# A change to a kernel

A Trainium2 kernel in raw Bass. Each change is traced through the code before it is run; then its result is given, and at the end why.

## The inputs

From the reference program:

~~~python
kernel_name = 'mk_seq_preln_d1_jaxref_r8_1b1e2f'
_drawn_inputs = setup_inputs
def setup_inputs(seed: int=0):
    np.random.seed(seed)
    _w = jnp.asarray
    def _L0_attn_setup():
        import jax, jax.numpy as jnp
        import numpy as np
        B, T, D = (2, 256, 128)
        H = 16
        HD = D // H
        key = jax.random.key(seed)
        ks = jax.random.split(key, 6)
        s = D ** (-0.5)
        x = jax.random.normal(ks[0], (B, T, D), dtype=jnp.float32)
        Wq = jax.random.normal(ks[1], (D, D), dtype=jnp.float32) * s
        Wk = jax.random.normal(ks[2], (D, D), dtype=jnp.float32) * s
        Wv = jax.random.normal(ks[3], (D, D), dtype=jnp.float32) * s
        Wo = jax.random.normal(ks[4], (D, D), dtype=jnp.float32) * s
        bo = jnp.zeros((D,), dtype=jnp.float32)
        return {'x': x, 'Wq': Wq, 'Wk': Wk, 'Wv': Wv, 'Wo': Wo, 'bo': bo}
    _L0_attn_in = _L0_attn_setup()
    def _L0_ffn_setup():
        import jax, jax.numpy as jnp
        import numpy as np
        TEMPERATURE = 1.0
        TOPK = 2
        key = jax.random.key(seed)
        ks = jax.random.split(key, 6)
        S, B, H, F, E = (256, 4, 128, 512, 8)
        x = jax.random.normal(ks[0], (S, B, H), dtype=jnp.float32)
        gate_w = jax.random.normal(ks[1], (E, H), dtype=jnp.float32) * (1.0 / np.sqrt(H))
        w1 = jax.random.normal(ks[2], (E, H, F), dtype=jnp.float32) * (1.0 / np.sqrt(H))
        b1 = jnp.zeros((E, F), dtype=jnp.float32)
        w2 = jax.random.normal(ks[3], (E, F, H), dtype=jnp.float32) * (1.0 / np.sqrt(F))
        b2 = jnp.zeros((E, H), dtype=jnp.float32)
        return {'x': x, 'gate_w': gate_w, 'w1': w1, 'b1': b1, 'w2': w2, 'b2': b2}
    _L0_ffn_in = _L0_ffn_setup()
    _d = {'L0_attn_x': _L0_attn_in['x'], 'L0_attn_Wq': _L0_attn_in['Wq'], 'L0_attn_Wk': _L0_attn_in['Wk'], 'L0_attn_Wv': _L0_attn_in['Wv'], 'L0_attn_Wo': _L0_attn_in['Wo'], 'L0_attn_bo': _L0_attn_in['bo'], 'L0_ffn_gate_w': _L0_ffn_in['gate_w'], 'L0_ffn_w1': _L0_ffn_in['w1'], 'L0_ffn_b1': _L0_ffn_in['b1'], 'L0_ffn_w2': _L0_ffn_in['w2'], 'L0_ffn_b2': _L0_ffn_in['b2']}
    _x0 = _d['L0_attn_x']
    _d['L0_attn_x'] = jax.random.normal(jax.random.fold_in(jax.random.key(seed), 1), (8, 512, 128), dtype=_x0.dtype)
    del _x0
    return _d
def setup_inputs(seed=0):
    import zlib
    import numpy as np
    out = dict(_drawn_inputs(seed))
    spreads = {'L0_attn_bo': (0.0, 0.1), 'L0_ffn_b1': (0.0, 0.274), 'L0_ffn_b2': (0.0, 0.1)}
    factors = {}
    for name, (base, spread) in spreads.items():
        noise = np.random.default_rng([zlib.crc32(name.encode()), seed]).standard_normal(out[name].shape)
        drawn = base * np.exp(spread * noise) if base else spread * noise
        out[name] = jnp.asarray(drawn.astype(out[name].dtype))
    for name, factor in factors.items():
        out[name] = (out[name] * factor).astype(out[name].dtype)
    return out
~~~

## The kernel

This version passes the check below. Parts that the changes do not touch are left out, as marked.

~~~python
from contextlib import ExitStack
import concourse.bass as bass
from concourse import mybir
F32 = mybir.dt.float32
BF16 = mybir.dt.bfloat16
U32 = mybir.dt.uint32
I32 = mybir.dt.int32
ALU = mybir.AluOpType
ACT = mybir.ActivationFunctionType
AX_X = mybir.AxisListType.X
P = 128
BATCH, T, D = 8, 512, 128
HEADS = 16
HD = D // HEADS
CH = T // P
TILES = BATCH * CH
GROUPS = 4
GH = HEADS // GROUPS
# ... lines 19 to 26 left out
SCALE = float(HD) ** -0.5
EPS = 1e-5
# ... lines 29 to 42 stand in the diff
YROWS = TILES * P * TOPK
# ... lines 44 to 66 stand in the diff
    return len(range(n, end, Y_RING))
RING = 3
# ... lines 69 to 85 left out
def at_least(eng, sem, n):
    if not isinstance(n, int) or n > 0:
        eng.wait_ge(sem, n)
# ... lines 89 to 101 left out
def layer(nc, x, wq, wk, wv, wo, bo, gate_w, w1, b1, w2, b2, out):
    with ExitStack() as ctx:
        def sb(name, shape, dt=F32):
            return ctx.enter_context(nc.sbuf_tensor(name, shape, dt))
        def ps(name, shape):
            return ctx.enter_context(nc.psum_tensor(name, shape, F32))
        def sem(name):
            return ctx.enter_context(nc.semaphore(name))
        def sems(name, n):
            return [sem(f"{name}{i}") for i in range(n)]
        x_all = sb("x_all", [P, TILES, D])
        stats = sb("stats", [P, TILES, 6])
# ... lines 114 to 132 left out
        pad_row = sb("pad_row", [P, XW])
# ... lines 134 to 153 left out
        b1T = sb("b1T", [P, E * FC])
# ... lines 155 to 169 stand in the diff
        rstd2 = sb("rstd2", [P, TILES])
        offset2 = sb("offset2", [P, TILES])
        lg = sb("lg", [P, TILES, E + 1])
        rmax, best2 = sb("rmax", [P, CH]), sb("best2", [P, CH])
        oh = sb("oh", [P, TOPK, CH, E])
        rest, rt, pos = (sb(n, [P, CH, E]) for n in ("rest", "rt", "pos"))
        prod = sb("prod", [P, TOPK, CH, E])
        dstf = sb("dstf", [P, TOPK, CH])
# ... lines 178 to 188 stand in the diff
        packed = sb("packed", [P, ROUNDS])
        turns = sb("turns", [P, ROUNDS], I32)
        token2i = sb("token2i", [P, TILES + 1], I32)
        xs_t = sb("xs_t", [P, ROUND, XW])
# ... lines 193 to 196 left out
        y_t = Os[:, 0, :].rearrange("p (n d) -> p n d", n=Y_RING)
# ... lines 198 to 205 stand in the diff
        psS = ps("psS", [P, RING, 512])
        psT = ps("psT", [P, RING, 512])
        psO = ps("psO", [P, 512])
# ... lines 209 to 214 stand in the diff
        slots_set, rows_cleared = sem("slots_set"), sem("rows_cleared")
        ln = sem("ln")
        var_done, std_done = sem("var_done"), sem("std_done")
        xn_ready, xT_ready, xT_copied = sems("xn_ready", 2), sems("xT_ready", 2), sems("xT_copied", 2)
        qkv_ready, first_parts, q_rest, rests, second_parts, v_copied = (
            sems(n, 2) for n in ("qkv_ready", "first_parts", "q_rest", "rests", "second_parts", "v_copied"))
        qsplit_done, ksplit_done = sems("qsplit_done", 2), sems("ksplit_done", 2)
        q_stored, k_stored = sems("q_stored", 2), sems("k_stored", 2)
# ... lines 223 to 228 left out
        prob_ready, prob_done, masked = sems("prob_ready", RING), sems("prob_done", RING), sem("masked")
        pv_first, pv_done = sem("pv_first"), sem("pv_done")
        heads_copied, headsT_ready, rsum_done, normed = (sem(n) for n in ("heads_copied", "headsT_ready", "rsum_done", "normed"))
        attnT_ready, attnT_copied, o_ready, x2_done = (sem(n) for n in ("attnT_ready", "attnT_copied", "o_ready", "x2_done"))
        gate_padded = sem("gate_padded")
        out_done, pool_turn, sp_turn = sem("out_done"), sem("pool_turn"), sem("sp_turn")
        moe_in, smallT, smallT_copied = sem("moe_in"), sem("smallT"), sem("smallT_copied")
# ... lines 236 to 248 stand in the diff
            sem(n) for n in ("xs_turned", "xsT_copied", "w1_copied", "h_ready", "relu_act", "relu_dve", "y_ready", "y_copied"))
        y_scattered = sems("y_scattered", Y_RING)
        QK_LOADS = 2 * PARTS * 16
        Q_STORES, K_STORES = GROUPS * 16, 16
# ... lines 253 to 263 stand in the diff
        def _(sp):
            x_v = x.rearrange("b (c p) d -> b p c d", p=P)
            sp.dma_start(x_all[:, 0:CH, :], x_v[0]).then_inc(x_in[0], 16)
            for dst, src in ((wq_sb, wq), (wk_sb, wk), (wv_sb, wv)):
                sp.dma_start(dst[:, :], src).then_inc(w_in, 16)
# ... lines 269 to 303 left out
            for u in range(2):
                sp.wait_ge(q_stored[u], Q_STORES * BATCH // 2)
# ... lines 306 to 317 stand in the diff
                             shiftT[:, g % 2, :].unsqueeze(1).to_broadcast([SHIFTS, GH, T])).then_inc(shift_loaded[g], 16)
            def step(b, g, last):
# ... lines 320 to 322 left out
                if g == 0:
                    sp.dma_start(w1_sb[:, bass.ds(b, 1), :].rearrange("p a f -> p (a f)"), w1[b]).then_inc(moe_in, 16)
# ... lines 325 to 331 left out
            load_shift(0, 0)
# ... lines 333 to 350 stand in the diff
                rows = token_y[b * CH * P * TOPK:(b + 1) * CH * P * TOPK, :].rearrange("(t p k) d -> p t (k d)", p=P, k=TOPK)
                sp.dma_start(yg[b].rearrange("p t k d -> p t (k d)"), rows).then_inc(results_loaded[b], 16)
            o_v = out.rearrange("b (c p) d -> b p c d", p=P)
            def store_out(b):
                sp.wait_ge(combined, (b + 1) * CH)
# ... lines 356 to 358 left out
            stored = 0
# ... lines 360 to 373 stand in the diff
            sp.wait_ge(out_done, 16 * BATCH)
        @block.gpsimd
        def _(pool):
# ... lines 377 to 383 left out
            for m in (identf, identb):
                pool.affine_select(out=m[:, :], in_=m[:, :], compare_op=ALU.not_equal, fill=1.0, base=0,
                                   pattern=[[-1, P]], channel_multiplier=1).then_inc(consts, 1)
            pool.affine_select(out=mask_qk[:, :], in_=mask_qk[:, :], compare_op=ALU.is_ge, fill=NEG, base=0,
                               pattern=[[-1, P]], channel_multiplier=1).then_inc(consts, 1)
            for i in range(PARTS):
                pool.affine_select(out=own[:, :], in_=own[:, :], compare_op=ALU.not_equal, fill=1.0,
                                   base=-(SHIFT0 + i * GH), pattern=[[-1, GH]], channel_multiplier=1)\
# ... lines 392 to 396 left out
            pool.memset(Vs[:, :, :, :, :], 0.0).then_inc(const_step, 1)
# ... lines 398 to 403 stand in the diff
            pool.memset(onesb[:, :], 1.0).then_inc(sort_consts, 1)
            pool.memset(ones_e[:, :], 1.0).then_inc(sort_consts, 1)
            pool.wait_ge(const_step, 10)
# ... lines 407 to 415 stand in the diff
                pool.tensor_tensor(kparts[:, u, 2, :], krest[:, u, :], kparts[:, u, 1, :], ALU.subtract)\
# ... lines 417 to 434 left out
            def mask(s, i):
# ... lines 436 to 439 left out
                first = c0 // apart * apart
                square = PT[:, first:first + GH * apart].rearrange("p (h n) -> p h n", h=GH)[:, :, c0 - first:c0 - first + P]
                pool.affine_select(out=square, in_=square, compare_op=ALU.is_ge, fill=0.0, base=0,
                                   pattern=[[0, GH], [1, P]], channel_multiplier=-1).then_inc(masked, 1)
            def split_shift(s, g):
# ... lines 445 to 457 left out
                pool.tensor_tensor(nparts[:, par, :, 2, :], nrest[:, par, :, :], nparts[:, par, :, 1, :], ALU.subtract)\
                    .then_inc(shift_split[par], 1)
            def scatter(b, number):
# ... lines 461 to 476 stand in the diff
                if not (last and g >= 2):
                    split_shift(s + 2, (g + 2) % GROUPS)
# ... lines 479 to 490 stand in the diff
                load_v(0, g)
# ... lines 492 to 498 left out
            def store_y(i):
                pool.wait_ge(y_copied, i + 1)
                pool.indirect_dma_start(
                    out=token_y, out_offset=bass.IndirectOffsetOnAxis(ap=y_row[:, i % (2 * Y_RING):i % (2 * Y_RING) + 1], axis=0),
                    in_=y_t[:, i % Y_RING, :], in_offset=None, bounds_check=YROWS - 1, oob_is_err=False)\
                    .then_inc(y_scattered[i % Y_RING], 16)
# ... lines 505 to 511 stand in the diff
            for g in range(GROUPS // 2):
                act.activation(Ks[96:128, g, :, :], own[96:128, :].unsqueeze(2).to_broadcast([32, GH, T]), ACT.Copy)\
                    .then_inc(slots_set, 1)
            def root(t0, t1, n):
                act.wait_ge(var_done, n)
                act.activation(rstd[:, t0:t1], lnt[:, 3, t0:t1], ACT.Sqrt).then_inc(std_done, 1)
# ... lines 518 to 549 left out
            def exps(s, n):
# ... lines 551 to 567 left out
            def copy_attention(b, bank):
# ... lines 569 to 571 left out
            def copy_rows(b, bank):
# ... lines 573 to 575 left out
            def normalise(b, c):
                t = b * CH + c
# ... lines 578 to 588 stand in the diff
                exps(s, 1)
                if not (first and g == 0):
# ... lines 591 to 623 left out
            act.wait_ge(routed, 1)
# ... lines 625 to 629 left out
            relu(0, expert_of(0, 0))
# ... lines 631 to 637 stand in the diff
                if i + 3 < NSLOTS:
                    copy_xs(i + 3)
# ... lines 640 to 653 stand in the diff
                pe.wait_ge(xn_ready[u], pair + 1)
                at_least(pe, xT_copied[u], pair)
# ... lines 656 to 676 left out
            for u in range(2):
                pe.wait_ge(v_copied[u], BATCH // 2)
# ... lines 679 to 685 stand in the diff
            def scores(s, b, g, a):
                bank, turn = score_turn(s, a)
                at_least(pe, scores_used[bank], turn)
# ... lines 689 to 738 left out
            def project(b, bank):
# ... lines 740 to 749 left out
            def logits(b, bank):
# ... lines 751 to 755 left out
            def count_rows(b, bank):
                pe.wait_ge(picks_done, b + 1)
                pe.matmul(bank[:, 0:CH * E], tri[:, :], picks[:, :, :].rearrange("p c e -> p (c e)"), start=True, stop=False)
                for c in range(CH - 1):
                    later = CH - 1 - c
                    pe.matmul(bank[:, (c + 1) * E:CH * E].rearrange("p (c e) -> p c e", e=E), onesb[:, :],
                              picks[:, c:c + 1, :].to_broadcast([P, later, E]), start=False, stop=(later == 1))
                for c in range(CH):
                    last = pe.matmul(bank[:, CH * E:(CH + 1) * E], onesb[:, :], picks[:, c, :], start=(c == 0), stop=(c == CH - 1))
                last.then_inc(ranks_ready, 1)
# ... lines 766 to 867 left out
            pe.wait_ge(routed, 1)
            turn_xs(0)
            turn_xs(1)
# ... lines 871 to 877 stand in the diff
                contract(i, expert_of(i, i))
# ... lines 879 to 892 stand in the diff
                if i == TAIL["logits"]:
                    logits(BATCH - 1, late)
                if i == TAIL["count7"]:
                    pe.wait_ge(logits_kept, BATCH)
                    count_rows(BATCH - 1, late)
        @block.vector
        def _(dve):
            links = [0]
            def link(ins):
                links[0] += 1
                ins.then_inc(ln, 1)
                dve.wait_ge(ln, links[0])
# ... lines 905 to 964 left out
            over_pairs(dve, body)
# ... lines 966 to 972 stand in the diff
            dve.tensor_copy(pad_row[:, TOKEN:BEST], token2i[:, TILES:]).then_inc(tokens_set, 1)
# ... lines 974 to 985 left out
            def norm(s, b, g, bank):
# ... lines 987 to 992 left out
                dst = attn[:, :, g * 32:(g + 1) * 32].rearrange("p j (h d) -> p j h d", h=GH)
# ... lines 994 to 1020 left out
            def refine_roots(b, n, part):
                y = guess2[:, :].bitcast(F32)
                if part == 0:
                    if n == 0:
                        dve.wait_ge(guess_step, (b + 1) * 4)
                    at_least(dve, root_step, (b * 3 + n) * 3)
                    dve.tensor_tensor(square2[:, :], y, y, ALU.mult).then_inc(root_step, 1)
                if part == 1:
                    dve.wait_ge(root_step, (b * 3 + n) * 3 + 1)
                    dve.tensor_tensor(near2[:, :], square2[:, :], half2[:, :], ALU.mult).then_inc(root_step, 1)
                if part == 2:
                    dve.wait_ge(root_step, (b * 3 + n) * 3 + 2)
                    dst = rstd2[:, b * CH:(b + 1) * CH] if n == 2 else y
                    dve.scalar_tensor_tensor(dst, near2[:, :], 1.5, y, ALU.add, ALU.mult).then_inc(root_step, 1)
            def offset_roots(b):
                tiles = slice(b * CH, (b + 1) * CH)
# ... lines 1037 to 1039 left out
            def wide(v, n=E):
                return v.unsqueeze(2).to_broadcast([P, v.shape[1], n])
            def across(v, n=CH):
                return v.unsqueeze(1).to_broadcast([P, n, v.shape[1]])
            def keep_logits(b, bank):
                scores = lg[:, b * CH:(b + 1) * CH, 0:E]
# ... lines 1046 to 1050 left out
            def best_expert(b, part):
                scores, best = lg[:, b * CH:(b + 1) * CH, 0:E], xn2[:, b * CH:(b + 1) * CH, BEST]
# ... lines 1053 to 1060 left out
            def second_expert(b, part):
                scores, second = lg[:, b * CH:(b + 1) * CH, 0:E], lg[:, b * CH:(b + 1) * CH, E]
# ... lines 1063 to 1072 left out
                if part == 3:
                    dve.tensor_tensor(rt[:, :, :], rt[:, :, :], across(back), ALU.mult).then_inc(second_step, 1)
                if part == 4:
                    dve.tensor_reduce(best2[:, :], rt[:, :, :], AX_X, ALU.min).then_inc(second_step, 1)
                if part == 5:
                    dve.tensor_tensor(oh[:, 1, :, :], across(back), wide(best2[:, :]), ALU.is_equal).then_inc(second_step, 1)
                if part == 6:
# ... lines 1080 to 1086 stand in the diff
                dve.wait_ge(ranks_kept, b + 1)
            def place_rows(b, part):
                if part == 0:
                    dve.tensor_tensor(prod[:, :, :, :], oh[:, :, :, :],
                                      pos[:, :, :].unsqueeze(1).to_broadcast([P, TOPK, CH, E]), ALU.mult).then_inc(place_step, 1)
                if part == 1:
                    dve.wait_ge(place_step, b * 2 + 1)
                    dve.tensor_reduce(dstf[:, :, :], prod[:, :, :, :], AX_X, ALU.add).then_inc(place_step, 1)
# ... lines 1095 to 1119 stand in the diff
                words = packed[:, r0:r1]
                link(dve.scalar_tensor_tensor(words, digit[-1], float(E), digit[-2], ALU.mult, ALU.add))
# ... lines 1122 to 1133 stand in the diff
                more = not (last and g >= 2)
                for a in range(NSCORE):
# ... lines 1136 to 1159 left out
                    if g == 2 and not first and a < 5:
                        for n in range(2 * a, min(2 * a + 2, 9)):
# ... lines 1162 to 1171 stand in the diff
                    maxima(s, 0, s, a)
# ... lines 1173 to 1189 left out
            def copy_y(i, e):
                dve.wait_ge(y_ready, i + 1)
                at_least(dve, y_scattered[i % Y_RING], i // Y_RING * 16)
                dve.tensor_tensor(y_t[:, i % Y_RING, :], ps_v[i % 2][:, 0:D], b2_b[:, bass.ts(e, D)], ALU.add).then_inc(y_copied, 1)
            def find_rows(i):
# ... lines 1195 to 1201 stand in the diff
                dve.wait_ge(results_loaded[b], 16)
                xt = x_all[:, t, :]
                dve.scalar_tensor_tensor(xt, yg[b][:, c, 0, :], wgt[:, 0, t:t + 1], xt, ALU.mult, ALU.add).then_inc(best_added, 1)
                dve.wait_ge(best_added, t + 1)
                dve.scalar_tensor_tensor(xt, yg[b][:, c, 1, :], wgt[:, 1, t:t + 1], xt, ALU.mult, ALU.add).then_inc(combined, 1)
            def tail(i):
                b = BATCH - 1
                if i == TAIL["norm"]:
                    norm(STEPS - 1, b, GROUPS - 1, late)
# ... lines 1211 to 1217 stand in the diff
                if i == TAIL["stats"]:
                    for c in range(CH):
                        batch_stats(b, c)
                if i == TAIL["roots"]:
                    batch_moments(b)
# ... lines 1223 to 1229 stand in the diff
                    keep_logits(b, late)
                    for part in range(3):
                        best_expert(b, part)
# ... lines 1233 to 1235 left out
                if i == TAIL["positions7"]:
                    positions(b, late)
                if i == TAIL["place7"]:
# ... lines 1239 to 1254 stand in the diff
            find_rows(1)
# ... lines 1256 to 1262 stand in the diff
                copy_y(i, expert_of(i, i))
                if i + 2 < NSLOTS:
# ... lines 1265 to 1289 left out
~~~

## The check

Each version is built for the chip and then run in the instruction-level simulator with its race detector on. The run must end, and the outputs must be finite and agree with the reference within bounds. A version can fail by a data race, a semaphore race, a deadlock, NaN or inf, wrong values, a read of memory that it has not written, or a refusal by the build. The simulator fills memory that was never written with NaN and refuses most reads of bytes that still belong to an earlier tile.

## Change 1, to the kernel above

~~~diff
--- before.py
+++ after.py
@@ -29,14 +29,16 @@
 NEG = -3.0e38
 E, F, TOPK = 8, 512, 2
 FC = F // P
-PHASES = 2
-FIRST = (0, 6)
-PHASE_BATCHES = (6, 2)
-FULL_BLOCKS = tuple(n * T // P for n in PHASE_BATCHES)
-CAP = tuple(n + 1 for n in FULL_BLOCKS)
-EMPTY = tuple(E * n for n in CAP)
-SLOTS = tuple((n * T * TOPK + E * (P - 1)) // P for n in PHASE_BATCHES)
-NSLOTS = sum(SLOTS)
+KNOWN = 5
+SORTED = (KNOWN, 6, BATCH)
+LISTS = len(SORTED)
+FULL_BLOCKS = tuple(n * T // P for n in SORTED)
+CAP = FULL_BLOCKS[-1] + 1
+EMPTY = E * CAP
+SLOT_ENDS = tuple((n * T * TOPK + E * (P - 1)) // P for n in SORTED)
+NSLOTS = SLOT_ENDS[-1]
+FIRST_SLOTS = -(-(KNOWN * T * TOPK - E * (P - 1)) // P)
+SLOTS = (FIRST_SLOTS, NSLOTS - FIRST_SLOTS)
 ROOT_MAGIC = float(0x5F3759DF)
 TOKEN, BEST = D, D + 1
 XW = D + 2
@@ -44,23 +46,19 @@
 ROUND = 4
 AHEAD = 6
 DIGITS = ROUND + 3
-TABLE0 = (0, -(-SLOTS[0] // ROUND) * ROUND)
 ROUNDS0 = (0, (SLOTS[0] - DIGITS) // ROUND + 1)
-ROUNDS = -(-(TABLE0[1] + SLOTS[1]) // ROUND)
+ROUNDS = -(-NSLOTS // ROUND)
 TABLE = ROUNDS * ROUND + DIGITS - ROUND
 Y_RING = 4
-TAIL = dict(count6=0, positions6=1, place6=2, heads=2, norm=3, attention=4, copy_attention=5, project=6, add=7, stats=8,
-            roots=9, refine=10, normalise=11, rows=13, copy_rows=13, logits=14, route7=15, second7=16, count7=17,
-            positions7=18, place7=19, blocks=20, slots=21, experts=22, pack=23, exps=24, weights=26)
-SCATTERS = {slot: number for number, slot in enumerate([*range(4, 28, 3), 28, 30, 33, 35, 38, 40, 43, 45])}
-FILL1 = 30
-RESULTS = SLOTS[0] + 3
-SUMS = SLOTS[0] + 5
-STORES = SLOTS[0] + 11
-def phase_of(b):
-    return int(b >= FIRST[1])
-def table(i):
-    return i if i < SLOTS[0] else TABLE0[1] + i - SLOTS[0]
+TAIL = dict(count6=0, positions6=1, place6=2, heads=0, norm=0, attention=1, copy_attention=2, project=3, add=4, stats=5,
+            roots=6, refine=7, offset=8, normalise=9, rows=11, copy_rows=12, logits=13, route7=14, second7=15, count7=16,
+            positions7=17, place7=18, blocks=18, lists=19, past=20, experts=21, slots=22, pack=23, exps=25, weights=27)
+SCATTERS = {slot: number for number, slot in enumerate([0, 1, 2, 3, 4, 5, 7, 8, 10, 11, 13, 14, *range(19, 27)], 4)}
+CLEARS = {19: (0,), 20: (1,), 21: (2,), 22: (3,), 23: (4,), 24: (5,), 25: (6, 7)}
+SUMS = SLOT_ENDS[0] + 5
+STORES = SUMS + 6
+def late_batch(b):
+    return int(b >= KNOWN)
 def on_ring_of(tasks, bank):
     return len(range(bank, tasks, RING))
 def on_ring(n, end):
@@ -155,15 +153,16 @@
         xn2 = sb("xn2", [P, TILES, XW])
         tri = sb("tri", [P, P], BF16)
         onesb = sb("onesb", [P, P], BF16)
-        NINTS = [E, E, E, E * FULL_BLOCKS[0], E * FULL_BLOCKS[1], SLOTS[0]]
+        NINTS = [E, E, E, E * (CAP - 1), SLOTS[1]]
         INT0 = [sum(NINTS[:i]) for i in range(len(NINTS) + 1)]
         ints = sb("ints", [P, INT0[-1]], I32)
         cst = sb("cst", [P, INT0[-1]])
         back = cst[:, INT0[0]:INT0[1]]
-        base = [cst[:, INT0[1 + p]:INT0[2 + p]] for p in range(PHASES)]
-        starts = [cst[:, INT0[3 + p]:INT0[4 + p]].rearrange("p (e n) -> p e n", e=E) for p in range(PHASES)]
-        slot_no = cst[:, INT0[5]:INT0[6]]
-        ones_e = sb("ones_e", [P, E])
+        base = cst[:, INT0[1]:INT0[2]]
+        region0 = cst[:, INT0[2]:INT0[3]]
+        starts = cst[:, INT0[3]:INT0[4]].rearrange("p (e n) -> p e n", e=E)
+        slot_no = cst[:, INT0[4]:INT0[5]]
+        ones_e = sb("ones_e", [P, LISTS * E])
         mv = sb("mv", [P, TILES, 2])
         var2, half2, square2, near2 = (sb(n, [P, CH]) for n in ("var2", "half2", "square2", "near2"))
         shifted2, guess2 = sb("shifted2", [P, CH], I32), sb("guess2", [P, CH], I32)
@@ -178,11 +177,14 @@
         picks = sb("picks", [P, CH, E], BF16)
         place = sb("place", [P, BATCH, TOPK, CH], I32)
         wgt = sb("wgt", [P, TOPK, TILES])
-        need = sb("need", [P, E, FULL_BLOCKS[0]])
-        nt, ends, gap = (sb(n, [P, E]) for n in ("nt", "ends", "gap"))
-        fill = sb("fill", [P, PHASES, E], I32)
-        past, ahead_of = sb("past", [P, SLOTS[0], E]), sb("ahead_of", [P, SLOTS[0], E])
-        blockf = sb("blockf", [P, SLOTS[0]])
+        need = sb("need", [P, E, CAP - 1])
+        full, full_ends, full_gap, full0 = (sb(n, [P, E]) for n in ("full", "full_ends", "full_gap", "full0"))
+        firsts = sb("firsts", [P, LISTS + 1, E])
+        counts, list_ends, ahead_of = (sb(n, [P, LISTS, E]) for n in ("counts", "list_ends", "ahead_of"))
+        gaps = sb("gaps", [P, LISTS * E])
+        fill = sb("fill", [P, E], I32)
+        past = sb("past", [P, SLOTS[1], LISTS * E])
+        blockf, wrapped, wrapped2 = (sb(n, [P, SLOTS[1]]) for n in ("blockf", "wrapped", "wrapped2"))
         expert = sb("expert", [P, TABLE])
         slot_expert = sb("slot_expert", [P, TABLE])
         block_no = sb("block_no", [P, TABLE], I32)
@@ -198,8 +200,7 @@
         yg = [v_all[:, :, :].rearrange("p t d -> p (t d)")[:, b * CH * TOPK * D:(b + 1) * CH * TOPK * D] for b in range(4)] \
             + [PT[:, b * CH * TOPK * D:(b + 1) * CH * TOPK * D] for b in range(4)]
         yg = [v.rearrange("p (t k d) -> p t k d", t=CH, k=TOPK) for v in yg]
-        xs_dram = [nc.dram_tensor(f"sorted_x{i}", [(EMPTY[i] + 1) * P, XW], F32, kind="Internal").ap()
-                   for i in range(PHASES)]
+        xs_dram = nc.dram_tensor("sorted_x", [(EMPTY + 1) * P, XW], F32, kind="Internal").ap()
         token_y = nc.dram_tensor("token_y", [YROWS, D], F32, kind="Internal").ap()
         q_dram = nc.dram_tensor("q_parts", [BATCH, GROUPS, PARTS, HD * GH, T], BF16, kind="Internal").ap()
         k_dram = nc.dram_tensor("k_parts", [BATCH, PARTS, GROUPS, HD * GH, T], BF16, kind="Internal").ap()
@@ -209,6 +210,7 @@
         psM = ps("psM", [P, 512])
         ps_v = [psO, psM]
         late = psS[:, 1, :]
+        late6 = psS[:, 0, 2 * P:]
         banks = [psT[:, 0, :], psT[:, 1, :], psT[:, 2, :], psS[:, 2, :]]
         x_in, w_in, wo_in, gate_in = sems("x_in", BATCH), sem("w_in"), sem("wo_in"), sem("gate_in")
         wperm, consts, const_step = sem("wperm"), sem("consts"), sem("const_step")
@@ -236,13 +238,13 @@
         pads_set, xs_cleared, filled = sem("pads_set"), sem("xs_cleared"), sem("filled")
         roots_ready, stats_done, moments_done, guess_step, root_step = (
             sem(n) for n in ("roots_ready", "stats_done", "moments_done", "guess_step", "root_step"))
-        best_step, second_step, place_step = sem("best_step"), sem("second_step"), sem("place_step")
+        best_step, second_step, place_step, full_step = (sem(n) for n in ("best_step", "second_step", "place_step", "full_step"))
         iotas, sort_consts, tokens_set = sem("iotas"), sem("sort_consts"), sem("tokens_set")
         xn2_ready, xn2T_ready, xn2T_copied, logits_ready, logits_kept = (
             sem(n) for n in ("xn2_ready", "xn2T_ready", "xn2T_copied", "logits_ready", "logits_kept"))
         picks_done, ranks_ready, ranks_kept, placed, routed, exp_done = (
             sem(n) for n in ("picks_done", "ranks_ready", "ranks_kept", "placed", "routed", "exp_done"))
-        scattered, combined, best_added = sems("scattered", PHASES), sem("combined"), sem("best_added")
+        scattered, combined, best_added = sems("scattered", 2), sem("combined"), sem("best_added")
         results_loaded = sems("results_loaded", BATCH)
         row_found, xs_loaded = sem("row_found"), sems("xs_loaded", ROUND)
         xs_turned, xsT_copied, w1_copied, h_ready, relu_act, relu_dve, y_ready, y_copied = (
@@ -253,11 +255,11 @@
         def expert_reader(eng):
             words = {}
             def expert_of(i, at):
-                k = table(at) // ROUND
+                k = at // ROUND
                 if k not in words:
                     words.clear()
                     words[k] = eng.value_load(turns[0:1, k:k + 1], min_val=0, max_val=E ** DIGITS - 1)
-                return words[k] // E ** (table(i) - k * ROUND) % E
+                return words[k] // E ** (i - k * ROUND) % E
             return expert_of
         block = ctx.enter_context(nc.Block())
         @block.sync
@@ -306,12 +308,11 @@
                 sp.wait_ge(k_stored[u], K_STORES * BATCH // 2)
             sp.wait_ge(pads_set, 1)
             sp.wait_ge(tokens_set, 1)
-            for p in range(PHASES):
-                sp.dma_start(xs_dram[p][EMPTY[p] * P:(EMPTY[p] + 1) * P, :], pad_row[:, :]).then_inc(xs_cleared, 16)
-            def clear_pads(p, e):
-                sp.wait_ge(filled, p + 1)
-                row = sp.value_load(fill[0:1, p, e:e + 1], min_val=0, max_val=EMPTY[p] * P - P)
-                sp.dma_start(xs_dram[p][bass.ds(row, P), :], pad_row[:, :]).then_inc(xs_cleared, 16)
+            sp.dma_start(xs_dram[EMPTY * P:(EMPTY + 1) * P, :], pad_row[:, :]).then_inc(xs_cleared, 16)
+            def clear_pads(e):
+                sp.wait_ge(filled, 1)
+                row = sp.value_load(fill[0:1, e:e + 1], min_val=0, max_val=EMPTY * P - P)
+                sp.dma_start(xs_dram[bass.ds(row, P), :], pad_row[:, :]).then_inc(xs_cleared, 16)
             def load_shift(s, g):
                 sp.wait_ge(shiftT_copied, s + 1)
                 sp.dma_start(Qs[SHIFT0:SHIFT0 + SHIFTS, g, :, :],
@@ -333,18 +334,19 @@
             for b in range(BATCH):
                 for g in range(GROUPS):
                     step(b, g, b == BATCH - 1)
-            for e in range(E):
-                clear_pads(0, e)
             def load(i):
-                p, n = int(i >= SLOTS[0]), i % ROUND
-                if i in (0, SLOTS[0]):
-                    sp.wait_ge(scattered[p], PHASE_BATCHES[p] * CH * TOPK * 16)
-                    sp.wait_ge(xs_cleared, (PHASES + (p + 1) * E) * 16)
-                    sp.wait_ge(routed, p + 1)
+                n = i % ROUND
+                if i == 0:
+                    sp.wait_ge(scattered[0], KNOWN * CH * TOPK * 16)
+                    sp.wait_ge(routed, 1)
+                if i == SLOTS[0]:
+                    sp.wait_ge(scattered[1], (BATCH - KNOWN) * CH * TOPK * 16)
+                    sp.wait_ge(xs_cleared, (1 + E) * 16)
+                    sp.wait_ge(routed, 2)
                 at_least(sp, xs_turned, i - ROUND + 1)
                 at_least(sp, row_found, i - ROUND + 1)
-                block_of = sp.value_load(block_no[0:1, table(i):table(i) + 1], min_val=0, max_val=EMPTY[p])
-                sp.dma_start(xs_t[:, n, :], xs_dram[p][bass.ts(block_of, P), :]).then_inc(xs_loaded[n], 16)
+                block_of = sp.value_load(block_no[0:1, i:i + 1], min_val=0, max_val=EMPTY)
+                sp.dma_start(xs_t[:, n, :], xs_dram[bass.ts(block_of, P), :]).then_inc(xs_loaded[n], 16)
             def results_of(b, end):
                 for n in range(Y_RING):
                     sp.wait_ge(y_scattered[n], on_ring(n, end) * 16)
@@ -360,14 +362,16 @@
             for i in range(NSLOTS):
                 if i + AHEAD < NSLOTS:
                     load(i + AHEAD)
-                if FILL1 <= i < FILL1 + E:
-                    clear_pads(1, i - FILL1)
-                if RESULTS <= i < RESULTS + PHASE_BATCHES[0]:
-                    results_of(i - RESULTS, SLOTS[0])
+                for e in CLEARS.get(i, ()):
+                    clear_pads(e)
+                if 0 <= i - SLOT_ENDS[0] - 3 < SORTED[0]:
+                    results_of(i - SLOT_ENDS[0] - 3, SLOT_ENDS[0])
+                if 0 <= i - SLOT_ENDS[1] - 3 < SORTED[1] - SORTED[0]:
+                    results_of(SORTED[0] + i - SLOT_ENDS[1] - 3, SLOT_ENDS[1])
                 if i >= STORES and (i - STORES) % CH == 0:
                     store_out(stored)
                     stored += 1
-            for b in range(FIRST[1], BATCH):
+            for b in range(SORTED[1], BATCH):
                 results_of(b, NSLOTS)
             for b in range(stored, BATCH):
                 store_out(b)
@@ -398,6 +402,7 @@
             pool.wait_ge(const_step, 8)
             pool.memset(Vs[:, :, :, :, HD:HD + 1], 1.0).then_inc(const_step, 1)
             pool.memset(gateT[:, :], 0.0).then_inc(gate_padded, 1)
+            pool.memset(gaps[:, LISTS * E - 1:], float(EMPTY)).then_inc(sort_consts, 1)
             pool.memset(pad_row[:, 0:D], 0.0).then_inc(pads_set, 1)
             pool.memset(tri[:, :], 0.0).then_inc(const_step, 1)
             pool.memset(expert[:, :], 0.0).then_inc(sort_consts, 1)
@@ -407,9 +412,8 @@
             pool.affine_select(out=tri[:, :], in_=tri[:, :], compare_op=ALU.is_ge, fill=1.0, base=0,
                                pattern=[[-1, P]], channel_multiplier=1).then_inc(sort_consts, 1)
             pool.iota(token2i[:, :], pattern=[[P * TOPK, TILES + 1]], base=0, channel_multiplier=TOPK).then_inc(iotas, 1)
-            for i, (pattern, first) in enumerate([([[1, E]], -E), ([[CAP[0] * P, E]], 0), ([[CAP[1] * P, E]], 0),
-                                                  ([[CAP[0] * P, E], [P, FULL_BLOCKS[0]]], 0),
-                                                  ([[CAP[1] * P, E], [P, FULL_BLOCKS[1]]], 0), ([[1, SLOTS[0]]], 0)]):
+            for i, (pattern, first) in enumerate([([[1, E]], -E), ([[CAP * P, E]], 0), ([[CAP, E]], 0),
+                                                  ([[CAP * P, E], [P, CAP - 1]], 0), ([[1, SLOTS[1]]], 0)]):
                 pool.iota(ints[:, INT0[i]:INT0[i + 1]], pattern=pattern, base=first, channel_multiplier=0).then_inc(iotas, 1)
             def third_k(pair, u):
                 pool.wait_ge(second_parts[u], pair + 1)
@@ -461,16 +465,14 @@
                 c, k = number // TOPK, number % TOPK
                 pool.wait_ge(placed, b + 1)
                 pool.indirect_dma_start(
-                    out=xs_dram[phase_of(b)], out_offset=bass.IndirectOffsetOnAxis(ap=place[:, b, k, c:c + 1], axis=0),
-                    in_=xn2[:, b * CH + c, :], in_offset=None).then_inc(scattered[phase_of(b)], 16)
+                    out=xs_dram, out_offset=bass.IndirectOffsetOnAxis(ap=place[:, b, k, c:c + 1], axis=0),
+                    in_=xn2[:, b * CH + c, :], in_offset=None).then_inc(scattered[late_batch(b)], 16)
             def step(b, g, first, last):
                 s = b * GROUPS + g
                 mask(s, 0)
                 if not (first and g == 0) and not (last and g > 0):
                     pool.wait_ge(pv_done, s)
                     load_v(b + (g + 3) // GROUPS, (g + 3) % GROUPS)
-                if last and g >= 2:
-                    scatter(b - 2, 4 * g - 8)
                 mask(s, 1)
                 mask(s, 3)
                 mask(s, 2)
@@ -479,12 +481,9 @@
                 if g < 2 and b >= 3:
                     scatter(b - 3, 4 + 2 * g)
                     scatter(b - 3, 5 + 2 * g)
-                if g >= 2 and b >= 2 and not last:
+                if g >= 2 and b >= 2:
                     scatter(b - 2, 2 * g - 4)
                     scatter(b - 2, 2 * g - 3)
-                if last and g >= 2:
-                    for number in range(4 * g - 7, 4 * g - 4):
-                        scatter(b - 2, number)
             pool.wait_ge(const_step, 9)
             pool.wait_ge(v_copied[0], 1)
             for g in range(GROUPS):
@@ -505,7 +504,7 @@
             for i in range(NSLOTS):
                 store_y(i)
                 if i in SCATTERS:
-                    scatter(FIRST[1] + SCATTERS[i] // (CH * TOPK), SCATTERS[i] % (CH * TOPK))
+                    scatter(KNOWN + SCATTERS[i] // (CH * TOPK), SCATTERS[i] % (CH * TOPK))
         @block.scalar
         def _(act):
             act.wait_ge(const_step, 7)
@@ -578,11 +577,10 @@
                 act.wait_ge(roots_ready, b + 1)
                 act.activation(xn2[:, t, 0:D], x_all[:, t, :], ACT.Identity, bias=offset2[:, t:t + 1],
                                scale=rstd2[:, t:t + 1]).then_inc(xn2_ready, 1)
-            def exp_logits(p):
-                act.wait_ge(logits_kept, FIRST[p] + PHASE_BATCHES[p])
-                act.wait_ge(picks_done, FIRST[p] + PHASE_BATCHES[p])
-                scores = lg[:, FIRST[p] * CH:(FIRST[p] + PHASE_BATCHES[p]) * CH, :]
-                act.activation(scores, scores, ACT.Exp).then_inc(exp_done, 1)
+            def exp_logits():
+                act.wait_ge(logits_kept, BATCH)
+                act.wait_ge(picks_done, BATCH)
+                act.activation(lg[:, :, :], lg[:, :, :], ACT.Exp).then_inc(exp_done, 1)
             def step(b, g, first, last):
                 s = b * GROUPS + g
                 exps(s, 0)
@@ -631,7 +629,7 @@
             copy_xs(2)
             copy_w1(2, expert_of(2, 0))
             for i in range(NSLOTS):
-                if i == table(i) and table(i) // ROUND == ROUNDS0[1]:
+                if i // ROUND == ROUNDS0[1]:
                     act.wait_ge(routed, 2)
                 if i + 1 < NSLOTS:
                     relu(i + 1, expert_of(i + 1, i))
@@ -640,14 +638,13 @@
                     copy_w1(i + 3, expert_of(i + 3, i))
                 if i == TAIL["copy_attention"]:
                     copy_attention(BATCH - 1, late)
-                if i == TAIL["normalise"]:
-                    for c in range(CH):
-                        normalise(BATCH - 1, c)
+                if 0 <= i - TAIL["normalise"] < 2:
+                    for c in range(2):
+                        normalise(BATCH - 1, 2 * (i - TAIL["normalise"]) + c)
                 if i == TAIL["copy_rows"]:
                     copy_rows(BATCH - 1, late)
                 if i == TAIL["exps"]:
-                    for p in range(PHASES):
-                        exp_logits(p)
+                    exp_logits()
         @block.tensor
         def _(pe):
             def turn_xn(pair, u):
@@ -679,7 +676,7 @@
                 pe.wait_ge(rests[u], BATCH // 2)
             pe.wait_ge(gate_in, 2 * 16)
             pe.wait_ge(wo_in, 2 * 16)
-            pe.wait_ge(sort_consts, 4)
+            pe.wait_ge(sort_consts, 5)
             pe.transpose(psS[:, 0, 0:E], gate_rows[:, :], identf[0:E, 0:E]).then_inc(smallT, 1)
             pe.transpose(psS[:, 0, E:E + E * FC], b1_rows[:, :], identf[0:E * FC, 0:E * FC]).then_inc(smallT, 1)
             pe.wait_ge(smallT_copied, 2)
@@ -871,7 +868,7 @@
             expand(0)
             turn_xs(2)
             for i in range(NSLOTS):
-                if i == table(i) and table(i) // ROUND == ROUNDS0[1]:
+                if i // ROUND == ROUNDS0[1]:
                     pe.wait_ge(routed, 2)
                 if i + 1 < NSLOTS:
                     expand(i + 1)
@@ -879,14 +876,13 @@
                 if i + 3 < NSLOTS:
                     turn_xs(i + 3)
                 if i == TAIL["heads"]:
-                    pe.wait_ge(ranks_kept, BATCH - 1)
                     turn_heads(STEPS - 1, GROUPS - 1, STEPS, late)
                 if i == TAIL["attention"]:
                     turn_attention(BATCH - 1, late)
                 if i == TAIL["project"]:
                     project(BATCH - 1, late)
                 if i == TAIL["count6"]:
-                    count_rows(BATCH - 2, late)
+                    count_rows(BATCH - 2, late6)
                 if i == TAIL["rows"]:
                     pe.wait_ge(x2_done, BATCH)
                     turn_rows(BATCH - 1, late)
@@ -966,7 +962,7 @@
             third_q(BATCH // 2 - 1, 1)
             dve.wait_ge(xb_done, BATCH)
             dve.wait_ge(iotas, 1 + len(NINTS))
-            dve.wait_ge(sort_consts, 4)
+            dve.wait_ge(sort_consts, 5)
             link(dve.tensor_copy(cst[:, :], ints[:, :]))
             dve.tensor_copy(xn2[:, :, TOKEN], token2i[:, 0:TILES])
             dve.memset(pad_row[:, BEST:], 1.0)
@@ -1080,7 +1076,7 @@
                     at_least(dve, ranks_ready, b)
                     dve.tensor_tensor(picks[:, :, :], oh[:, 0, :, :], oh[:, 1, :, :], ALU.add).then_inc(picks_done, 1)
             def positions(b, bank):
-                first = base[phase_of(b)]
+                first = base
                 dve.wait_ge(ranks_ready, b + 1)
                 link(dve.tensor_tensor(pos[:, :, :], bank[:, 0:CH * E].rearrange("p (c e) -> p c e", e=E), across(first), ALU.add))
                 dve.tensor_tensor(first, bank[:, CH * E:(CH + 1) * E], first, ALU.add).then_inc(ranks_kept, 1)
@@ -1095,25 +1091,67 @@
                 if part == 2:
                     dve.wait_ge(place_step, b * 2 + 2)
                     dve.tensor_copy(place[:, b, :, :], dstf[:, :, :]).then_inc(placed, 1)
-            def find_blocks(p):
-                n = FULL_BLOCKS[p]
-                dve.tensor_copy(fill[:, p, :], base[p]).then_inc(filled, 1)
-                link(dve.tensor_tensor(need[:, :, 0:n], wide(base[p], n), starts[p], ALU.is_gt))
-                link(dve.tensor_reduce(nt[:, :], need[:, :, 0:n], AX_X, ALU.add))
-                link(dve.tensor_tensor_scan(ends[:, :], ones_e[:, :], nt[:, :], 0.0, ALU.mult, ALU.add))
-                link(dve.tensor_scalar(gap[:, :], nt[:, :], -1.0, float(CAP[p]), ALU.mult, ALU.add))
-            def find_slots(p):
-                n, t0 = SLOTS[p], TABLE0[p]
-                link(dve.tensor_tensor(past[:, 0:n, :], wide(slot_no[:, 0:n]), across(ends[:, :], n), ALU.is_ge))
-                link(dve.tensor_tensor(ahead_of[:, 0:n, :], past[:, 0:n, :], across(gap[:, :], n), ALU.mult))
-                link(dve.tensor_reduce(blockf[:, 0:n], ahead_of[:, 0:n, :], AX_X, ALU.add))
-                link(dve.tensor_tensor(blockf[:, 0:n], blockf[:, 0:n], slot_no[:, 0:n], ALU.add))
-                link(dve.tensor_scalar(block_no[:, t0:t0 + n], blockf[:, 0:n], float(EMPTY[p]), None, ALU.min))
-            def find_experts(p):
-                n, t0 = SLOTS[p], TABLE0[p]
-                link(dve.tensor_reduce(blockf[:, 0:n], past[:, 0:n, :], AX_X, ALU.add))
-                link(dve.tensor_scalar(expert[:, t0:t0 + n], blockf[:, 0:n], float(E - 1), None, ALU.min))
-                link(dve.tensor_scalar(slot_expert[:, t0:t0 + n], expert[:, t0:t0 + n], float(-E), None, ALU.add))
+            def blocks_of(n, op):
+                return dve.tensor_tensor(need[:, :, 0:n], wide(base, n), starts[:, :, 0:n], op)
+            def known_blocks(part):
+                n = FULL_BLOCKS[0]
+                at_least(dve, full_step, part)
+                if part == 0:
+                    dve.tensor_tensor(need[:, :, 0:n], wide(base, n), starts[:, :, 1:n + 1], ALU.is_ge).then_inc(full_step, 1)
+                if part == 1:
+                    dve.tensor_reduce(full[:, :], need[:, :, 0:n], AX_X, ALU.add).then_inc(full_step, 1)
+                if part == 2:
+                    blocks_of(n, ALU.is_gt).then_inc(full_step, 1)
+                if part == 3:
+                    dve.tensor_reduce(firsts[:, 1, :], need[:, :, 0:n], AX_X, ALU.add).then_inc(full_step, 1)
+            def first_lists():
+                dve.wait_ge(full_step, 4)
+                link(blocks_of(FULL_BLOCKS[1], ALU.is_gt))
+                link(dve.tensor_reduce(firsts[:, 2, :], need[:, :, 0:FULL_BLOCKS[1]], AX_X, ALU.add))
+                link(dve.tensor_scalar(full_gap[:, :], full[:, :], -1.0, float(CAP), ALU.mult, ALU.add))
+                link(dve.tensor_tensor_scan(full_ends[:, :], ones_e[:, 0:E], full[:, :], 0.0, ALU.mult, ALU.add))
+                link(dve.tensor_tensor(full0[:, :], full_ends[:, :], full[:, :], ALU.subtract))
+                link(dve.tensor_scalar(full0[:, :], full0[:, :], float(SLOTS[0]), None, ALU.min))
+                link(dve.scalar_tensor_tensor(firsts[:, 0, :], full_ends[:, :], float(SLOTS[0]), full0[:, :], ALU.min, ALU.subtract))
+                link(dve.tensor_tensor(counts[:, 0:LISTS - 1, :], firsts[:, 1:LISTS, :], firsts[:, 0:LISTS - 1, :], ALU.subtract))
+            def first_slots():
+                n = SLOTS[0]
+                seen = past[:, 0:n, 0:E]
+                link(dve.tensor_tensor(seen, wide(slot_no[:, 0:n]), across(full_ends[:, :], n), ALU.is_ge))
+                link(dve.tensor_reduce(expert[:, 0:n], seen, AX_X, ALU.add))
+                link(dve.tensor_scalar(slot_expert[:, 0:n], expert[:, 0:n], float(-E), None, ALU.add))
+                link(dve.tensor_tensor(seen, seen, across(full_gap[:, :], n), ALU.mult))
+                link(dve.tensor_reduce(blockf[:, 0:n], seen, AX_X, ALU.add))
+                link(dve.tensor_tensor(block_no[:, 0:n], blockf[:, 0:n], slot_no[:, 0:n], ALU.add))
+            def last_blocks():
+                dve.tensor_copy(fill[:, :], base).then_inc(filled, 1)
+                link(blocks_of(FULL_BLOCKS[2], ALU.is_gt))
+                link(dve.tensor_reduce(firsts[:, LISTS, :], need[:, :, 0:FULL_BLOCKS[2]], AX_X, ALU.add))
+            def last_lists():
+                flat = [v[:, :, :].rearrange("p n e -> p (n e)") for v in (counts, list_ends, ahead_of)]
+                link(dve.tensor_tensor(counts[:, LISTS - 1, :], firsts[:, LISTS, :], firsts[:, LISTS - 1, :], ALU.subtract))
+                link(dve.tensor_tensor(ahead_of[:, :, :], firsts[:, 0:LISTS, :], across(region0, LISTS), ALU.add))
+                link(dve.tensor_tensor_scan(flat[1], ones_e[:, :], flat[0], 0.0, ALU.mult, ALU.add))
+                link(dve.tensor_tensor(flat[2], flat[2], flat[0], ALU.add))
+                link(dve.tensor_tensor(flat[2], flat[2], flat[1], ALU.subtract))
+                link(dve.tensor_tensor(gaps[:, 0:LISTS * E - 1], flat[2][:, 1:], flat[2][:, 0:LISTS * E - 1], ALU.subtract))
+            def last_past():
+                ends = list_ends[:, :, :].rearrange("p n e -> p (n e)")
+                link(dve.tensor_tensor(past[:, :, :], wide(slot_no, LISTS * E), across(ends, SLOTS[1]), ALU.is_ge))
+            def last_experts():
+                dst = expert[:, SLOTS[0]:NSLOTS]
+                link(dve.tensor_reduce(blockf[:, :], past[:, :, :], AX_X, ALU.add))
+                link(dve.tensor_scalar(blockf[:, :], blockf[:, :], float(LISTS * E - 1), None, ALU.min))
+                dve.tensor_scalar(wrapped[:, :], blockf[:, :], float(E), float(-E), ALU.is_ge, ALU.mult)
+                link(dve.tensor_scalar(wrapped2[:, :], blockf[:, :], float(2 * E), float(-E), ALU.is_ge, ALU.mult))
+                link(dve.tensor_tensor(wrapped[:, :], wrapped[:, :], wrapped2[:, :], ALU.add))
+                link(dve.tensor_tensor(dst, blockf[:, :], wrapped[:, :], ALU.add))
+                link(dve.tensor_scalar(slot_expert[:, SLOTS[0]:NSLOTS], dst, float(-E), None, ALU.add))
+            def last_slots():
+                link(dve.tensor_tensor(past[:, :, :], past[:, :, :], across(gaps[:, :], SLOTS[1]), ALU.mult))
+                link(dve.tensor_reduce(blockf[:, :], past[:, :, :], AX_X, ALU.add))
+                link(dve.scalar_tensor_tensor(blockf[:, :], blockf[:, :], ahead_of[:, 0, 0:1], slot_no, ALU.add, ALU.add))
+                link(dve.tensor_scalar(block_no[:, SLOTS[0]:NSLOTS], blockf[:, :], float(EMPTY), None, ALU.min))
             def pack_experts(p):
                 r0, r1 = (ROUNDS0 + (ROUNDS,))[p:p + 2]
                 digit = [expert[:, r0 * ROUND + n:(r1 - 1) * ROUND + n + 1:ROUND] for n in range(DIGITS)]
@@ -1122,12 +1160,11 @@
                 for d in reversed(digit[:-2]):
                     link(dve.scalar_tensor_tensor(words, words, float(E), d, ALU.mult, ALU.add))
                 dve.tensor_copy(turns[:, r0:r1], words).then_inc(routed, 1)
-            def weights(p):
-                tiles = slice(FIRST[p] * CH, (FIRST[p] + PHASE_BATCHES[p]) * CH)
-                dve.wait_ge(exp_done, p + 1)
-                link(dve.tensor_reduce(wgt[:, 1, tiles], lg[:, tiles, 0:E], AX_X, ALU.add))
-                link(dve.reciprocal(wgt[:, 0, tiles], wgt[:, 1, tiles]))
-                link(dve.tensor_tensor(wgt[:, 1, tiles], lg[:, tiles, E], wgt[:, 0, tiles], ALU.mult))
+            def weights():
+                dve.wait_ge(exp_done, 1)
+                link(dve.tensor_reduce(wgt[:, 1, :], lg[:, :, 0:E], AX_X, ALU.add))
+                link(dve.reciprocal(wgt[:, 0, :], wgt[:, 1, :]))
+                link(dve.tensor_tensor(wgt[:, 1, :], lg[:, :, E], wgt[:, 0, :], ALU.mult))
             def step(b, g, first, last):
                 s = b * GROUPS + g
                 ahead = (s + 2, b + (g + 2) // GROUPS, (g + 2) % GROUPS)
@@ -1162,10 +1199,11 @@
                             refine_roots(b - 1, n // 3, n % 3)
                     if g == 2 and not first and a == 5:
                         offset_roots(b - 1)
+                    if g == 3 and b == KNOWN + 1 and a < 4:
+                        known_blocks(a)
                 if last and g == 2:
-                    find_blocks(0)
-                    find_slots(0)
-                    find_experts(0)
+                    first_lists()
+                    first_slots()
                     pack_experts(0)
             for s in range(2):
                 for a in range(NSCORE):
@@ -1195,7 +1233,7 @@
                 n = i % ROUND
                 dve.wait_ge(xs_loaded[n], (i // ROUND + 1) * 16)
                 dve.scalar_tensor_tensor(y_row[:, i % (2 * Y_RING):i % (2 * Y_RING) + 1], xs_t[:, n, BEST:XW],
-                                         slot_expert[:, table(i):table(i) + 1], xs_t[:, n, TOKEN:BEST],
+                                         slot_expert[:, i:i + 1], xs_t[:, n, TOKEN:BEST],
                                          ALU.not_equal, ALU.add).then_inc(row_found, 1)
             def combine(t):
                 b, c = t // CH, t % CH
@@ -1211,7 +1249,7 @@
                 if i == TAIL["add"]:
                     add_attention(b, late)
                 if i == TAIL["positions6"]:
-                    positions(b - 1, late)
+                    positions(b - 1, late6)
                 if i == TAIL["place6"]:
                     for part in range(3):
                         place_rows(b - 1, part)
@@ -1223,7 +1261,10 @@
                     for part in range(3):
                         guess_roots(b, part)
                 if i == TAIL["refine"]:
-                    for n in range(9):
+                    for n in range(5):
+                        refine_roots(b, n // 3, n % 3)
+                if i == TAIL["offset"]:
+                    for n in range(5, 9):
                         refine_roots(b, n // 3, n % 3)
                     offset_roots(b)
                 if i == TAIL["route7"]:
@@ -1239,16 +1280,19 @@
                     for part in range(3):
                         place_rows(b, part)
                 if i == TAIL["blocks"]:
-                    find_blocks(1)
+                    last_blocks()
+                if i == TAIL["lists"]:
+                    last_lists()
+                if i == TAIL["past"]:
+                    last_past()
+                if i == TAIL["experts"]:
+                    last_experts()
                 if i == TAIL["slots"]:
-                    find_slots(1)
-                if i == TAIL["experts"]:
-                    find_experts(1)
+                    last_slots()
                 if i == TAIL["pack"]:
                     pack_experts(1)
                 if i == TAIL["weights"]:
-                    for p in range(PHASES):
-                        weights(p)
+                    weights()
             dve.wait_ge(moe_in, (1 + 2 * E) * 16)
             dve.wait_ge(routed, 1)
             find_rows(0)
@@ -1256,7 +1300,7 @@
             relu(0, expert_of(0, 0))
             summed = 0
             for i in range(NSLOTS):
-                if i == table(i) and table(i) // ROUND == ROUNDS0[1]:
+                if i // ROUND == ROUNDS0[1]:
                     dve.wait_ge(routed, 2)
                 if i + 1 < NSLOTS:
                     relu(i + 1, expert_of(i + 1, i))
~~~

### Trace

1. Hunks in order.
- Constants: `KNOWN`, `SORTED`, one `CAP`, `SLOTS`, new `TAIL`, `SCATTERS`, `CLEARS`.
- SBUF: `ints`/`cst` get new sections, `ones_e` is 24 wide, and `need`, `full*`, `firsts`, `counts`, `list_ends`, `gaps`, `past`, `wrapped*` are new or resized.
- DRAM and PSUM: one `xs_dram`; `late6 = psS[:, 0, 2 * P:]`.
- Semaphores: `full_step` added, `scattered` split at batch 5.
- SP: `clear_pads`, `load`, `results_of` timing.
- Pool: `gaps` memset, iotas, scatter order.
- ACT: one `exp_logits`, normalise over two slots.
- PE: `ranks_kept` wait removed, count6 on `late6`, `sort_consts` 5.
- DVE: find_* replaced by known_blocks, first_*, last_*; refine split; one `weights`.

2. Constants. FULL_BLOCKS = (20, 24, 32), CAP = 33, EMPTY = 264. SLOT_ENDS = 6136//128 = 47, 7160//128 = 55, 9208//128 = 71. FIRST_SLOTS = ceil(4104/128) = 33, so SLOTS = (33, 38). ROUNDS0[1] = 26//4+1 = 7, ROUNDS = 18, TABLE = 75. Are 33 full blocks guaranteed after five batches? There are 5120 rows and at most 127 left over per expert, so the full blocks number at least 32.06, hence 33. They are.

3. Which batches does `base` hold when `known_blocks` runs? It runs at b=6, g=3. Pool's `scatter(b - 2, ...)` from g=2 implies batch 4 is placed. Batch 5's roots are only refined at b=6, g=2, so it cannot be counted yet. `first_lists` runs at b=7, g=2, where the old code also took six batches. The calls to `positions` in the step are left out, but these neighbours fix them.

4. `known_blocks` hazards. Part 0 writes `need`, part 1 reduces it after `full_step` 1, part 2 rewrites it after 2, part 3 reads after 3. `first_lists` waits for 4 before rewriting it. `starts[:, :, 1:n+1]` is 1:21 of 32. Visibility of `base` comes from `dve.wait_ge(ranks_kept, b + 1)` in `positions`.

5. First slots. For slot s the block is s plus the sum of (33 − full_e) over passed experts, which equals 33e plus the offset. With s ≤ 32 and a total of at least 33, expert stays ≤ 7. `firsts[0]` = min(ends, 33) − min(ends − full, 33): the blocks consumed per expert. Each dependent step is wrapped in `link`, and `seen` is [P,33,8] throughout.

6. Later slots. A_j = firsts + region0 + counts − list_ends, and block = s + A_0 + the passed gaps, which telescopes to s + A_j. When all 24 lists are passed, the last gap adds 264; A_23 + s ≥ 231, so `ALU.min` gives 264, the pad block. Who writes `gaps[:, 23]`? Pool's memset, counted by `sort_consts`; increments are gaps, expert, onesb, ones_e, tri = 5, matching `dve.wait_ge(sort_consts, 5)`. Iotas are 1+5, matching `1 + len(NINTS)`.

7. `last_experts`. `wrapped` is written without `link`, then `wrapped2` is linked, then both are read. VectorE is a strict FIFO per the Trainium skill's page on PSUM, and a linked later instruction separates writer and reader; the Vector page says one intervening op removes the stale read. Values: 23 gives −8 −8, so expert 7. `ahead_of[:, 0, 0:1]` is a linked [P,1] scalar. Legal.

8. Packing. Words 0 to 6 read expert up to 24+6 = 30, all below 33. Words 7 to 17 read up to 68+6 = 74 = TABLE−1; 71 to 74 hold the memset zero. Readers first use word 7 at i=28, where `i // ROUND == ROUNDS0[1]` waits `routed` 2; DVE gives it at slot 23. `expert_of(i + 3, i)` needs digit at most 6. DVE writes `turns[:, 7:18]` while others read 0 to 6: disjoint.

9. Scatter count. Batch 5 numbers 0 to 3 go in the last step, b=7, g=2 and 3. `SCATTERS` holds 12+8 = 20 entries numbered 4 to 23: batch 5's 4 to 7, batch 6 at slots 4 to 14, batch 7 at 19 to 26. `scattered[1]` reaches 24·16, which `load(33)` awaits; `scattered[0]` reaches 40·16. placed 7 comes at slot 2 and placed 8 at slot 18, both before their use.

10. Can a scatter of batch 5, 6 or 7 touch a block being loaded? Slots 0 to 32 read only blocks full after batch 4, while later rows start at `base`, beyond them. `clear_pads` writes [fill, fill+128), past every real row; a count of at most 4096 plus 128 fits 33 blocks. The prior version already let `clear_pads` DMAs and scatters fly together in one DRAM tensor, so disjoint rows are judged as disjoint.

11. SP deadlock. At i=19 SP waits `filled`, given by DVE at slot 18; loads through 25 are already issued, so slot 18 can run. At i=27 `load(33)` waits the last scatter, pool slot 26, needing xs up to about 29; loads through 32 are out. `CLEARS` sends all eight by i=25, before the wait of (1+8)·16.

12. Results. Slots 0 to 46 cover every block with rows of batches 0 to 4, because list 0 ends within 47; 55 covers batch 5. `results_of(b)` runs at i=50..54 and batch 5 at 58. The combine lines are left out; at one tile per slot from 52, 19 tiles precede the end, below batch 6. Stores at 58, 62, 66, 70 need 4 to 16 tiles, ready by slot 67.

13. `late` chain. The removed `ranks_kept` wait guarded `late` against positions6, which now reads `late6`. heads 0, norm 0, attention 1, copy 2, project 3, add 4, offset 8, normalise 9 and 10, rows 11, copy 12, logits 13, route 14, count7 16 with its `logits_kept` wait. Producer never follows consumer. refine covers n = 0..4 then 5..8.

14. `late6` shares bank psS 0. The body of `turn_xs` is left out; two turns before `expand(0)` and the 2·P offset suggest columns 0 to 255 hold two transposes. `count_rows` writes columns 256 to 295. Its matmuls are contiguous in PE order, so no other `first_mm` lands inside its group, and clearing bits leaves the transposed data alone. The read in `positions` waits `ranks_ready`. Could DVE's read collide with a PE transpose in the same bank? The skill's PSUM page calls that a collision on the chip. If that layout holds, the two-buffer transposes already let PE write one half while ACT reads the other in this bank, and that version passes, which points to byte-level checking. This stays the open risk.

15. `exp_logits` waits both semaphores at 8, from slots 14 and 15; `weights` at 27 waits `exp_done` 1, before sums at 52. SBUF growth is under about 1.5 KiB; the total cannot be formed.

16. Weighing: no fault is established. The riskiest access is DVE's `late6` read beside PE's transposes, followed by loads beside scatters, closed by `FIRST_SLOTS` and `scattered[1]`. The forecast is a pass, with a bank-level race as the main alternative.

Verdict before the run: it passes the check (chance of passing: 77 in 100).

### Result

The version failed with a data race.

~~~text
PsumBankConflict: PSUM bank conflict (core 0): Activation READ(psS) and the earlier PE WRITE(psS) both use PSUM bank 0, partitions 0-31, and nothing orders them: the earlier instruction is PE instruction #2570 and engine Activation is only synchronized with PE instructions through #2558.
Prior Instruction I-10842 :  PE Matmult out=[dt.float32@psS_set+288:[[1536, 128], [1, 8]]] in=[dt.bfloat16@picks_set+24:[[32, 128], [1, 8]], dt.bfloat16@onesb_set:[[128, 128], [1, 128]]] start_tensor_calc=False stop_tensor_calc=True tile_size=(128, 128) tile_position=(0, 0)  update:S[ranks_ready]++1
Current Instruction I-4646 : ACT Activation wait:S[h_ready]>=2 out=[dt.float32@xsT_set+128:[[256, 128], [1, 128]]] in=[dt.float32@psS_set:[[1536, 128], [1, 128]], 0, 1, 0] func=ActivationFunctionType.Copy  update:S[xsT_copied]++1
~~~

## Trying a fix

PE #2570 is the last `count_rows` matmul. Its output, `psS_set+288`, is column 256 + 32 of bank 0: the `late6` counts, with `CH * E` = 32. The ACT copy reads columns 0 to 127 of that bank and is ordered only through PE #2558, likely `turn_xs(3)`, issued before `count6`. Disjoint columns do not help, because ordering goes by bank. The definition `late6 = psS[:, 0, 2 * P:]` set this off; the `late6` read in `positions` has the same slip. A repair needs a bank whose users are all ordered. `late` is idle between `add` at slot 4 and `rows` at 11, so batch 6 can be counted there at 5, after `x2_done`, with `turn_rows` waiting for `ranks_kept`. Waits around bank 0 would tie every copy to the counts. Batch 6's scatters move behind its placement.

~~~diff
--- before.py
+++ after.py
@@ -51,8 +51,8 @@
 TABLE = ROUNDS * ROUND + DIGITS - ROUND
 Y_RING = 4
-TAIL = dict(count6=0, positions6=1, place6=2, heads=0, norm=0, attention=1, copy_attention=2, project=3, add=4, stats=5,
+TAIL = dict(count6=5, positions6=6, place6=7, heads=0, norm=0, attention=1, copy_attention=2, project=3, add=4, stats=5,
             roots=6, refine=7, offset=8, normalise=9, rows=11, copy_rows=12, logits=13, route7=14, second7=15, count7=16,
             positions7=17, place7=18, blocks=18, lists=19, past=20, experts=21, slots=22, pack=23, exps=25, weights=27)
-SCATTERS = {slot: number for number, slot in enumerate([0, 1, 2, 3, 4, 5, 7, 8, 10, 11, 13, 14, *range(19, 27)], 4)}
+SCATTERS = {slot: number for number, slot in enumerate([0, 1, 2, 3, 8, 9, 10, 11, 13, 14, 16, 17, *range(19, 27)], 4)}
 CLEARS = {19: (0,), 20: (1,), 21: (2,), 22: (3,), 23: (4,), 24: (5,), 25: (6, 7)}
 SUMS = SLOT_ENDS[0] + 5
@@ -211,5 +211,4 @@
         ps_v = [psO, psM]
         late = psS[:, 1, :]
-        late6 = psS[:, 0, 2 * P:]
         banks = [psT[:, 0, :], psT[:, 1, :], psT[:, 2, :], psS[:, 2, :]]
         x_in, w_in, wo_in, gate_in = sems("x_in", BATCH), sem("w_in"), sem("wo_in"), sem("gate_in")
@@ -883,7 +882,9 @@
                     project(BATCH - 1, late)
                 if i == TAIL["count6"]:
-                    count_rows(BATCH - 2, late6)
+                    pe.wait_ge(x2_done, BATCH)
+                    count_rows(BATCH - 2, late)
                 if i == TAIL["rows"]:
                     pe.wait_ge(x2_done, BATCH)
+                    pe.wait_ge(ranks_kept, BATCH - 1)
                     turn_rows(BATCH - 1, late)
                 if i == TAIL["logits"]:
@@ -1250,5 +1251,5 @@
                     add_attention(b, late)
                 if i == TAIL["positions6"]:
-                    positions(b - 1, late6)
+                    positions(b - 1, late)
                 if i == TAIL["place6"]:
                     for part in range(3):
~~~

The counts leave bank 0, and `x2_done` and `ranks_kept` order both ends of their use of `late`. Placement at slot 7 precedes the first batch 6 scatter at slot 8; the scatter list still has 20 entries, and batch 7's routing at 14 comes later. New waits look back at earlier slots, so a deadlock is unlikely. The main risk is a hidden fault later on: DRAM loads beside scatters in one tensor, or the new slot tables. Chance of passing: 73 in 100.

The patched version passed the check.

The run confirms that counting batch 6 on `late` removes the conflict; the patched version was not run on a chip. The patch cures the fault. It gives up the early count: count6 moves from slot 0 to 5, and batch 6's last scatter from 14 to 17. "Tie every copy to the counts" is too wide: only the accesses around count6 would need order. `turn_xs(3)` and what `x2_done` covers rest on left-out lines.

## Why change 1 failed

The Trainium skill's page on PSUM gives the rule: TensorE writes and ScalarE reads in one bank and quadrant raise `PSUM_COLLISION` when they overlap in time, even at disjoint columns, and the reader can get wrong data. That is the harm on a chip. Before the change the counts stood on `late`, apart from the transposes, and PE's wait for `ranks_kept` held `turn_heads` back until they were read.

The trace in hindsight. Step 14 found the right bank and then let it go. It wrote that the two-buffer transposes "already let PE write one half while ACT reads the other", "which points to byte-level checking". That overlap was assumed, never shown, so it was no evidence of how the checker works. The same step asked only about DVE's read against PE's transposes. It checked no order between PE's count matmuls and ACT's copy of the transposes, and so missed the reported pair.

Printed code pointed to the bank by elimination: `banks` takes psT 0 to 2 and psS 2, `ps_v` takes psO and psM, and `late` takes psS 1. Of eight banks only psS 0 is left for the transposes. `count_rows` has no wait on `xsT_copied`; its only wait is `picks_done`.

Step 13 was right that the removed `ranks_kept` wait had guarded `late`. What the move still owed was an order between the counts' writes and reads and the other engines' accesses to the new bank, and step 14 did not establish one. The patched version keeps the constants, lists and result timing of steps 2, 6 and 12, and it passes.

To carry over. When a change moves a PSUM result into spare columns of a bank in use, find what orders its writes, and the reads of it, against every other engine's access to that bank and quadrant; disjoint columns do not help.
